# Tensor-engine program reordered so that matmuls on rounded (hi) parts start before the remainders (lo) are ready, with one attention query projection moved ahead of the first slot

A Trainium2 kernel in raw Bass, reviewed for correctness before it was run.

## The reference

~~~python
import numpy as np
import jax
import jax.numpy as jnp
def _softmax(x, axis=-1):
    return jax.nn.softmax(x, axis=axis)
def _gelu(x):
    return jax.nn.gelu(x, approximate=True)
def _silu(x):
    return jax.nn.silu(x)
def _sigmoid(x):
    return jax.nn.sigmoid(x)
def _layernorm(x, axis=-1, eps=1e-05):
    m = jnp.mean(x, axis=axis, keepdims=True)
    v = jnp.var(x, axis=axis, keepdims=True)
    return (x - m) / jnp.sqrt(v + eps)
def _scatter_add(tgt, idx, src, axis=0):
    return tgt.at[idx].add(src)
def _segment_sum(src, seg, n):
    return jax.ops.segment_sum(src, seg, n)
kernel_name = 'mk_macaron_d1_jaxref_r8_652b7c'
def setup_inputs(seed: int=0):
    np.random.seed(seed)
    _w = jnp.asarray
    def _L0_attn_setup():
        import jax, jax.numpy as jnp
        import numpy as np
        import math
        B, S, DM = (1, 256, 512)
        H, HKV, HD = (32, 8, 128)
        EPS = 1e-06
        NEG_INF = -1e+30
        def _alibi_slopes(n_heads: int) -> np.ndarray:
            start = 2 ** (-2 ** (-(math.log2(n_heads) - 3)))
            return np.array([start * start ** i for i in range(n_heads)], dtype=np.float32)
        def _rmsnorm(t, w):
            tf = t.astype(jnp.float32)
            inv = jax.lax.rsqrt(jnp.mean(tf * tf, axis=-1, keepdims=True) + EPS)
            return (tf * inv * w).astype(t.dtype)
        key = jax.random.key(seed)
        ks = jax.random.split(key, 5)
        std = 0.02
        return {'x': jax.random.normal(ks[0], (B, S, DM), dtype=jnp.float32), 'Wq': jax.random.normal(ks[1], (H * HD, DM), dtype=jnp.float32) * std, 'Wk': jax.random.normal(ks[2], (HKV * HD, DM), dtype=jnp.float32) * std, 'Wv': jax.random.normal(ks[3], (HKV * HD, DM), dtype=jnp.float32) * std, 'Wo': jax.random.normal(ks[4], (H * HD, DM), dtype=jnp.float32).T * (std / math.sqrt(2 * 32)), 'q_norm_w': jnp.ones((HD,), dtype=jnp.float32), 'k_norm_w': jnp.ones((HD,), dtype=jnp.float32)}
    _L0_attn_in = _L0_attn_setup()
    def _L0_ffn_setup():
        import jax, jax.numpy as jnp
        import numpy as np
        B, S, H, I, R = (4, 32, 512, 1792, 4)
        def _anemll_linear(x, w, su, sv):
            w_eff = w * (su @ sv)
            return jnp.einsum('bsh,oh->bso', x, w_eff)
        key = jax.random.key(seed)
        ks = jax.random.split(key, 10)
        sd = 0.02
        return {'x': jax.random.normal(ks[0], (B, S, H), dtype=jnp.float32), 'gate_w': jax.random.normal(ks[1], (I, H), dtype=jnp.float32) * sd, 'gate_su': jax.random.normal(ks[2], (I, R), dtype=jnp.float32) * 0.5, 'gate_sv': jax.random.normal(ks[3], (R, H), dtype=jnp.float32) * 0.5, 'up_w': jax.random.normal(ks[4], (I, H), dtype=jnp.float32) * sd, 'up_su': jax.random.normal(ks[5], (I, R), dtype=jnp.float32) * 0.5, 'up_sv': jax.random.normal(ks[6], (R, H), dtype=jnp.float32) * 0.5, 'down_w': jax.random.normal(ks[7], (H, I), dtype=jnp.float32) * sd, 'down_su': jax.random.normal(ks[8], (H, R), dtype=jnp.float32) * 0.5, 'down_sv': jax.random.normal(ks[9], (R, I), dtype=jnp.float32) * 0.5}
    _L0_ffn_in = _L0_ffn_setup()
    _d = {'L0_attn_x': _L0_attn_in['x'], 'L0_attn_Wq': _L0_attn_in['Wq'], 'L0_attn_Wk': _L0_attn_in['Wk'], 'L0_attn_Wv': _L0_attn_in['Wv'], 'L0_attn_Wo': _L0_attn_in['Wo'], 'L0_attn_q_norm_w': _L0_attn_in['q_norm_w'], 'L0_attn_k_norm_w': _L0_attn_in['k_norm_w'], 'L0_ffn_gate_w': _L0_ffn_in['gate_w'], 'L0_ffn_gate_su': _L0_ffn_in['gate_su'], 'L0_ffn_gate_sv': _L0_ffn_in['gate_sv'], 'L0_ffn_up_w': _L0_ffn_in['up_w'], 'L0_ffn_up_su': _L0_ffn_in['up_su'], 'L0_ffn_up_sv': _L0_ffn_in['up_sv'], 'L0_ffn_down_w': _L0_ffn_in['down_w'], 'L0_ffn_down_su': _L0_ffn_in['down_su'], 'L0_ffn_down_sv': _L0_ffn_in['down_sv']}
    _x0 = _d['L0_attn_x']
    _d['L0_attn_x'] = jax.random.normal(jax.random.fold_in(jax.random.key(seed), 1), (2, 512, 512), dtype=_x0.dtype)
    del _x0
    return _d
def reference(L0_attn_x, L0_attn_Wq, L0_attn_Wk, L0_attn_Wv, L0_attn_Wo, L0_attn_q_norm_w, L0_attn_k_norm_w, L0_ffn_gate_w, L0_ffn_gate_su, L0_ffn_gate_sv, L0_ffn_up_w, L0_ffn_up_su, L0_ffn_up_sv, L0_ffn_down_w, L0_ffn_down_su, L0_ffn_down_sv):
    def _L0_attn_ref(x, Wq, Wk, Wv, Wo, q_norm_w, k_norm_w):
        import jax, jax.numpy as jnp
        import numpy as np
        import math
        B, S, DM = (1, 256, 512)
        H, HKV, HD = (32, 8, 128)
        EPS = 1e-06
        NEG_INF = -1e+30
        def _alibi_slopes(n_heads: int) -> np.ndarray:
            start = 2 ** (-2 ** (-(math.log2(n_heads) - 3)))
            return np.array([start * start ** i for i in range(n_heads)], dtype=np.float32)
        def _rmsnorm(t, w):
            tf = t.astype(jnp.float32)
            inv = jax.lax.rsqrt(jnp.mean(tf * tf, axis=-1, keepdims=True) + EPS)
            return (tf * inv * w).astype(t.dtype)
        b, s, _ = x.shape
        G = H // HKV
        q = (x @ Wq.T).reshape(b, s, H, HD).transpose(0, 2, 1, 3)
        k = (x @ Wk.T).reshape(b, s, HKV, HD).transpose(0, 2, 1, 3)
        v = (x @ Wv.T).reshape(b, s, HKV, HD).transpose(0, 2, 1, 3)
        q = _rmsnorm(q, q_norm_w)
        k = _rmsnorm(k, k_norm_w)
        qg = q.reshape(b, HKV, G, s, HD)
        scores = jnp.einsum('bkgqd,bksd->bkgqs', qg, k) / math.sqrt(HD)
        slopes = jnp.asarray(_alibi_slopes(H)).reshape(HKV, G)
        pos = jnp.arange(s, dtype=jnp.float32)
        rel = pos[None, :] - pos[:, None]
        bias = jnp.where(rel > 0, NEG_INF, slopes[:, :, None, None] * rel)
        attn = jax.nn.softmax(scores + bias[None], axis=-1)
        out = jnp.einsum('bkgqs,bksd->bkgqd', attn, v)
        out = out.reshape(b, H, s, HD).transpose(0, 2, 1, 3).reshape(b, s, H * HD)
        return out @ Wo.T
    def _L0_ffn_ref(x, gate_w, gate_su, gate_sv, up_w, up_su, up_sv, down_w, down_su, down_sv):
        import jax, jax.numpy as jnp
        import numpy as np
        B, S, H, I, R = (4, 32, 512, 1792, 4)
        def _anemll_linear(x, w, su, sv):
            w_eff = w * (su @ sv)
            return jnp.einsum('bsh,oh->bso', x, w_eff)
        a = _anemll_linear(x, gate_w, gate_su, gate_sv)
        b = _anemll_linear(x, up_w, up_su, up_sv)
        d = jax.nn.silu(a) * b
        return _anemll_linear(d, down_w, down_su, down_sv)
    x = L0_attn_x
    x = x + 0.5 * _L0_ffn_ref(_layernorm(x, axis=-1), L0_ffn_gate_w, L0_ffn_gate_su, L0_ffn_gate_sv, L0_ffn_up_w, L0_ffn_up_su, L0_ffn_up_sv, L0_ffn_down_w, L0_ffn_down_su, L0_ffn_down_sv)
    x = x + _L0_attn_ref(_layernorm(x, axis=-1), L0_attn_Wq, L0_attn_Wk, L0_attn_Wv, L0_attn_Wo, L0_attn_q_norm_w, L0_attn_k_norm_w)
    x = x + 0.5 * _L0_ffn_ref(_layernorm(x, axis=-1), L0_ffn_gate_w, L0_ffn_gate_su, L0_ffn_gate_sv, L0_ffn_up_w, L0_ffn_up_su, L0_ffn_up_sv, L0_ffn_down_w, L0_ffn_down_su, L0_ffn_down_sv)
    return x
_drawn_inputs = setup_inputs
def setup_inputs(seed=0):
    import zlib
    import numpy as np
    out = dict(_drawn_inputs(seed))
    spreads = {'L0_attn_q_norm_w': (1.0, 0.2), 'L0_attn_k_norm_w': (1.0, 0.2)}
    factors = {}
    for name, (base, spread) in spreads.items():
        noise = np.random.default_rng([zlib.crc32(name.encode()), seed]).standard_normal(out[name].shape)
        drawn = base * np.exp(spread * noise) if base else spread * noise
        out[name] = jnp.asarray(drawn.astype(out[name].dtype))
    for name, factor in factors.items():
        out[name] = (out[name] * factor).astype(out[name].dtype)
    return out
~~~

## The kernel before

This version passed the check below.

Parts that the change does not touch are left out, as marked.

~~~python
import itertools
from collections import namedtuple
from contextlib import ExitStack
import numpy as np
import concourse.bass as bass
from concourse import mybir
F32, F32R, I32 = mybir.dt.float32, mybir.dt.float32r, mybir.dt.int32
ALU = mybir.AluOpType
ACT = mybir.ActivationFunctionType
AX = mybir.AxisListType
P = 128
BANKS = 8
B, S, DM = 2, 512, 512
KC = DM // P
TB = S // P
H, HKV, HD = 32, 8, 128
G = H // HKV
QW = G * HD
QKW = QW + HD
QKVW = QKW + HD
FI = 1792
R = 4
CH = 2
STACK = 2 * 4 * R
STEPS = FI // P // CH
KINDS = ("gu0", "gu1", "down")
NK = len(KINDS)
LN_EPS, RMS_EPS = 1e-5, 1e-6
MASKED = -1e30
NEWTONS = 3
ROOT_MAGIC = 1597463007.0
SLOPE0 = 2 ** -(2 ** -(np.log2(H) - 3))
assert abs(SLOPE0 ** G - 0.5) < 1e-12
COLS = dict(gu0=2 * DM, gu1=2 * DM, down=CH * DM)
START = dict(gu0=0, gu1=2 * DM, down=4 * DM)
FFN_W = 4 * DM + CH * DM
BLOCK = 2 * 2 * P
assert FFN_W == KC * QKVW and G * DM <= FFN_W
SEVEN = {1: ("a11", "b11", "y"), 2: ("a12", "b21", "x"), 6: ("s2", "t2", "y"), 5: ("s1", "t1", "z"),
         7: ("s3", "t3", "y"), 4: ("a22", "t4", "y"), 3: ("s4", "b22", "z")}
Y_BANKS, Z_BANKS = range(0, 2), range(2, 4)
PLAIN = (0, STEPS - 1), (0,)
A = ("a11", "a12", "a21", "a22")
MIXES = ("t1", "t2", "t3", "t4")
GATED = ((0, 0), (1, 1), (1, 0), (0, 1))
UNITS = HKV * B * TB
LEAD = 4
CHUNKS = KC + 2
AHEAD = CHUNKS - KC
Result = namedtuple("Result", "bank nth")
def build(nc, scaled, x, ffn_w, ffn_fac, ffn_fix, factor_lo, w_qkv, w_o, norm_w, out):
# ... lines 52 to 54 left out
    with ExitStack() as ctx:
        def sb(name, shape, dt=F32, stack=ctx):
            return stack.enter_context(nc.sbuf_tensor(name, [P, *shape], dt))
        def semaphore(name):
            return ctx.enter_context(nc.semaphore(name))
        full = [semaphore(f"full{i}") for i in range(BANKS)]
        evac = [semaphore(f"evac{i}") for i in range(BANKS)]
        banks = [ctx.enter_context(nc.psum_tensor(f"bank{i}", [P, 512], F32)) for i in range(BANKS)]
        x_in = [semaphore(f"x_in{t}") for t in range(B * TB)]
        fix_in, norm_in, x_out = semaphore("fix_in"), semaphore("norm_in"), semaphore("x_out")
        w_in = {k: semaphore(f"w_in_{k}") for k in (*KINDS, "qkv", "o")}
        w_out = {k: semaphore(f"w_out_{k}") for k in KINDS}
        fac_in = {k: semaphore(f"fac_in_{k}") for k in KINDS}
        fix_hi, fac_hi, ffn_hi, qkv_hi, o_hi = (semaphore(f"{n}_hi") for n in ("fix", "fac", "ffn", "qkv", "o"))
        xn_hi, d_hi_done, kT_hi_done, qT_hi_done, probT_hi_done, oT_hi_done = (
            semaphore(f"{n}_hi_done") for n in ("xn", "d", "kT", "qT", "probT", "oT"))
        rows_copied, v_hi_done, exp_done, prob_done = (semaphore(n) for n in ("rows_copied", "v_hi_done", "exp_done", "prob_done"))
        fix_lo, fac_lo, ffn_lo, qkv_lo, o_lo = (semaphore(f"{n}_lo") for n in ("fix", "fac", "ffn", "qkv", "o"))
        xn_pool_done = semaphore("xn_pool_done")
        squares_done, rows_normed, bias_done, q_scale_done, ident_done, zeroed = (
            semaphore(n) for n in ("squares_done", "rows_normed", "bias_done", "q_scale_done", "ident_done", "zeroed"))
        weights_mixed, whole_done = semaphore("weights_mixed"), semaphore("whole_done")
        mix_done, mix_hi_done, mix_lo_done, silu_done, product_done = (
            semaphore(n) for n in ("mix_done", "mix_hi_done", "mix_lo_done", "silu_done", "product_done"))
        xn_done, d_done, sums_done, root_done, ln_root_done, inverse_done, own = (
            semaphore(n) for n in ("xn_done", "d_done", "sums_done", "root_done", "ln_root_done", "inverse_done", "own"))
# ... lines 81 to 86 left out
        ROOTS = 2 * (G + 1)
# ... lines 88 to 96 left out
        LEFT, RIGHT = lo_rows[:, 0:1], lo_rows[:, 1:2]
# ... lines 98 to 135 left out
        prob = sb("prob", [G, S])
        probT_h, probT_l = sb("probT_h", [TB, G, P], F32R), sb("probT_l", [TB, G, P], F32R)
        oT_h, oT_l = sb("oT_h", [G, P], F32R), sb("oT_l", [G, P], F32R)
        sums = sb("sums", [2, G + 1])
        neg_top, total, inverse = (sb(n, [G]) for n in ("neg_top", "total", "inverse"))
        whole = bias[:, :, :].rearrange("p g c -> p (g c)").rearrange("p (k c) -> p k c", k=KC)
        room = [early_room, late_room]
        qkv_raw = late_room[0][:, 0:KC * QKVW].rearrange("p (k c) -> p k c", k=KC)
        o_raw = late_room[0][:, 0:G * DM].rearrange("p (k c) -> p k c", k=G)
        qkv_h, qkv_l = ([part[:, k * QKVW:(k + 1) * QKVW] for k in range(KC)] + [more[:, k, :] for k in range(AHEAD)]
                        for part, more in zip(late_room[1:], (ahead_h, ahead_l)))
        def unit(n):
            g, bi = divmod(n, B * TB)
            return g, *divmod(bi, TB)
        def seven(p, s):
            return s not in PLAIN[p]
        def gate_nth(p, s, c, b):
            return (p * STEPS + s) * CH * B + (GATED.index((c, b)) if seven(p, s) else b * CH + c)
        SCALES = [(0, kind) for kind in KINDS] + [(1, kind) for kind in KINDS] + [(2, "gu0"), (2, "gu1")]
        for s in range(2, STEPS - 1):
            SCALES += [(s + 1, "gu0"), (s + 1, "gu1"), (s, "down")]
        SCALES.append((STEPS - 1, "down"))
        SPLITS = []
        for p in range(2):
            SPLITS += [(p, 0, block) for block in (*A, "d0", "d1")] + [(p, 1, "a11"), (p, 1, "a12")]
            for s in range(1, STEPS):
                downs = [(p, s, "d0"), (p, s, "d1")]
# ... lines 163 to 165 left out
                SPLITS += [(p, s, block) for block in (("s1", "s2", "s3", "a22", "s4") if s == 1 else ("a22", "s2", "s1", "s3", "s4"))]
                after = [(p, s + 1, "a11"), (p, s + 1, "a12")] if s + 1 < STEPS else []
                SPLITS += downs + after if s == 1 else after + downs
                if after and not seven(p, s + 1):
                    SPLITS += [(p, s + 1, "a21"), (p, s + 1, "a22")]
        def split_nth(p, s, block):
            return SPLITS.index((p, s, block))
        def kind_of(block):
            return "down" if block[0] == "d" else "gu0" if block in ("a11", "a12") else "gu1"
        def place(p, block):
            raw, h, l = room[p]
            mixed, mixed_h, mixed_l, _ = more[p]
            if block[0] in "ad":
                at = ("a11", "a12", "a21", "a22", "d0", "d1").index(block)
                return tuple(t[:, at * BLOCK:(at + 1) * BLOCK] for t in (raw, h, l))
            m = int(block[1]) - 1
# ... lines 182 to 185 left out
        def sevens(p, s):
            return sum(seven(*at) for at in itertools.product(range(2), range(STEPS)) if at <= (p, s))
        def xn_nth(L, b, t):
            return (L * B + b) * TB + t
        XN_DVE = [(L, b, t) for L, b in ((0, 0), (0, 1), (1, 0), (1, 1), (2, 1)) for t in range(TB)]
        XN_POOL = [(2, 0, t) for t in range(TB)]
        LN_ORDER = [(0, 0, 0), (0, 1, 0), (1, 0, 0), (1, 1, 0), (2, 0, 0), (2, 1, 0)]
        MIX_ORDER = (0, 2, 1, 3)
        def mixed_tokens(p, at):
            return mixes[p][2][:, at, :, :]
        def probT_nth(n, j):
            turns = sum(unit(u)[2] + 1 for u in range(n))
            return turns + j
        results = {}
        def tensor_program():
            made, taken, rotation = [0] * BANKS, [0] * BANKS, [range(BANKS)]
            def result(*key, bank=None):
                if bank is None:
                    bank = min(rotation[0], key=lambda i: taken[i])
                made[bank] += 1
                taken[bank] = len(results) + 1
                r = results[key] = Result(bank, made[bank])
                if r.nth > 1:
                    pe.wait_ge(evac[r.bank], r.nth - 1)
                return r, banks[r.bank]
            def matmul3(bank, left, right, first, last, more=False):
                (lh, ll), (rh, rl) = left, right
                pe.matmul(bank, lh, rh, start=first, stop=False, skip_group_check=more)
                pe.matmul(bank, lh, rl, start=False, stop=False, skip_group_check=more)
                return pe.matmul(bank, ll, rh, start=False, stop=last, skip_group_check=more)
            def scale_weights(s, kind):
                pe.wait_ge(fac_lo, SCALES.index((s, kind)) + 1)
                if s == 0:
                    pe.wait_ge(fix_lo, 2 if kind == "down" else 1)
                for half in range(2):
                    r, bank = result("scale", s, kind, half)
                    if kind == "down":
                        last = pe.matmul(bank[:, :], fac_all[kind][:, half * P:(half + 1) * P], fix_all[:, DM:2 * DM],
                                         start=True, stop=True)
                    else:
                        for n in range(KC // 2):
                            k = half * (KC // 2) + n
                            last = pe.matmul(bank[:, n * 2 * P:(n + 1) * 2 * P], fix_all[:, k * P:(k + 1) * P], fac_all[kind][:, :],
                                             start=True, stop=True, skip_group_check=True)
                    last.then_inc(full[r.bank], 1)
            def turn_normed(L, b, blocks=range(TB)):
                for t in blocks:
                    if (L, b, t) in XN_POOL:
                        pe.wait_ge(xn_pool_done, XN_POOL.index((L, b, t)) + 1)
                    else:
                        pe.wait_ge(xn_done, XN_DVE.index((L, b, t)) + 1)
                    r, bank = result("xn", L, b, t)
                    for k in range(KC):
                        last = pe.transpose(bank[:, k * P:(k + 1) * P], xn[:, t, k * P:(k + 1) * P], ident[:, :])
                    last.then_inc(full[r.bank], 1)
            def gate_up(p, s, c, b, halves=(0, 1)):
                _, w_h, w_l = room[p]
                pe.wait_ge(ffn_lo, split_nth(p, s, A[2 * c + 1]) + 1)
                turned = results["xn", 2 * p, b, TB - 1]
                pe.wait_ge(evac[turned.bank], turned.nth)
                for half in halves:
                    r, bank = result("gate_up", p, s, c, b, half)
                    for k in range(KC):
                        w = START[KINDS[c]] + (2 * k + half) * P
                        w = slice(w, w + P)
                        tokens = slice(b * S, (b + 1) * S)
                        last = matmul3(bank[:, :], (w_h[:, w], w_l[:, w]), (xnT_hi[:, k, tokens], xnT_lo[:, k, tokens]),
                                       k == 0, k == KC - 1)
                    last.then_inc(full[r.bank], 1)
            def down(p, s, b, blocks=range(TB)):
                _, w_h, w_l = room[p]
                _, _, d_hi, d_lo = gated[p]
                pe.wait_ge(ffn_lo, split_nth(p, s, "d1") + 1)
                pe.wait_ge(d_done, max(gate_nth(p, s, c, b) for c in range(CH)) + 1)
                for t in blocks:
                    r, bank = result("down", p, s, b, t)
                    tokens = slice(t * P, (t + 1) * P)
                    for c in range(CH):
                        w = START["down"] + c * DM
                        w = slice(w, w + DM)
                        last = matmul3(bank[:, :], (d_hi[:, c, b, tokens], d_lo[:, c, b, tokens]), (w_h[:, w], w_l[:, w]),
                                       c == 0, c == CH - 1)
                    last.then_inc(full[r.bank], 1)
            def product(p, s, m):
                block, tokens, sum_in = SEVEN[m]
                _, w_h, w_l = place(p, block)
                pe.wait_ge(ffn_lo, split_nth(p, s, block) + 1)
                if tokens in MIXES:
                    at = MIXES.index(tokens)
                    pe.wait_ge(mix_lo_done, p * len(MIXES) + at + 1)
                    t_h, t_l = (t[:, at, :, :] for t in mixes[p][:2])
                else:
                    k, b = 2 * (int(tokens[1]) - 1), int(tokens[2]) - 1
                    t_h, t_l = (t[:, k:k + 2, b * S:(b + 1) * S] for t in (xnT_hi, xnT_lo))
                for half in range(2):
                    bank = {"x": None, "y": Y_BANKS[half], "z": Z_BANKS[half]}[sum_in]
                    r, bank = result("product", p, s, m, half, bank=bank)
                    for k in range(2):
                        w = slice((2 * k + half) * P, (2 * k + half + 1) * P)
                        last = matmul3(bank[:, :], (w_h[:, w], w_l[:, w]), (t_h[:, k, :], t_l[:, k, :]),
                                       k == 0 and m in (1, 2, 5), k == 1, True)
                    last.then_inc(full[r.bank], 1)
            def ffn_first(p):
                gate_up(p, 0, 1, 0)
                turn_normed(2 * p, 1)
                down(p, 0, 0)
                gate_up(p, 0, 0, 1)
                if p == 0:
                    scale_weights(1, "gu0")
                gate_up(p, 0, 1, 1)
                if p == 0:
                    scale_weights(1, "gu1")
                rotation[0] = range(4, BANKS)
            def ffn_second(p):
                product(p, 1, 1)
                product(p, 1, 2)
                down(p, 0, 1)
                if p == 0:
# ... lines 304 to 319 left out
                product(p, s, 6)
                if p == 0:
                    scale_weights(s + 1, "gu1")
                down(p, s - 1, 1)
                if p == 0:
                    scale_weights(s, "down")
                product(p, s, 5)
                product(p, s, 7)
                product(p, s, 4)
                product(p, s, 3)
            def ffn_last(p):
                if p == 0:
                    rotation[0] = range(BANKS)
                    gate_up(p, STEPS - 1, 0, 0, (0,))
                    down(p, STEPS - 2, 0)
                    gate_up(p, STEPS - 1, 0, 0, (1,))
                    down(p, STEPS - 2, 1)
                    scale_weights(STEPS - 1, "down")
                    gate_up(p, STEPS - 1, 1, 0)
                    gate_up(p, STEPS - 1, 0, 1, (0,))
                    down(p, STEPS - 1, 0)
                else:
                    down(p, STEPS - 1, 0)
                    down(p, STEPS - 1, 1)
            def from_ffn_to_attention():
                gate_up(0, STEPS - 1, 0, 1, (1,))
                gate_up(0, STEPS - 1, 1, 1)
                turn_normed(1, 0)
                down(0, STEPS - 1, 1)
                for n in range(LEAD):
                    project(n, "q")
                    project(n, "kv")
                    if n == 1:
                        turn_normed(1, 1, (0, 1))
                turn_rows(0)
                turn_normed(1, 1, (2, 3))
            def project(n, part):
                g, b, t = unit(n)
                cols = slice(0, QW) if part == "q" else slice(QW, QKVW)
                if g == 0:
                    turned = results["xn", 1, b, t]
                    pe.wait_ge(evac[turned.bank], turned.nth)
                tokens = slice(b * S + t * P, b * S + (t + 1) * P)
                r, bank = result(part, n)
                for k in range(KC):
                    if n % (B * TB) == 0:
                        pe.wait_ge(qkv_lo, g * KC + k + 1)
                    at = (g * KC + k) % CHUNKS
                    last = matmul3(bank[:, 0:cols.stop - cols.start], (xnT_hi[:, k, tokens], xnT_lo[:, k, tokens]),
                                   (qkv_h[at][:, cols], qkv_l[at][:, cols]), k == 0, k == KC - 1)
                last.then_inc(full[r.bank], 1)
            def turn_rows(n):
                pe.wait_ge(rows_normed, n + 1)
                r, bank = result("turn_q", n)
                for h in range(G):
                    last = pe.transpose(bank[:, h * P:(h + 1) * P], rows[:, n % LEAD, h, :], ident[:, :])
                last.then_inc(full[r.bank], 1)
                r, bank = result("turn_k", n)
                pe.transpose(bank[:, 0:P], rows[:, n % LEAD, G, :], ident[:, :]).then_inc(full[r.bank], 1)
            def scores(n):
                keys = (unit(n)[2] + 1) * P
                turned_q, turned_k = results["turn_q", n], results["turn_k", n]
                pe.wait_ge(evac[turned_q.bank], turned_q.nth)
                pe.wait_ge(evac[turned_k.bank], turned_k.nth)
                for h in range(G):
                    r, bank = result("scores", n, h)
                    last = matmul3(bank[:, 0:keys], (qT_h[:, h, :], qT_l[:, h, :]), (kT_h[:, 0:keys], kT_l[:, 0:keys]), True, True)
                    last.then_inc(full[r.bank], 1)
            def turn_probabilities(n):
                for j in range(unit(n)[2] + 1):
                    r, bank = result("turn_prob", n, j)
                    for h in range(G):
                        if j == 0:
                            pe.wait_ge(prob_done, n * G + h + 1)
                        last = pe.transpose(bank[:, h * P:(h + 1) * P], prob[:, h, j * P:(j + 1) * P], ident[:, :])
                    last.then_inc(full[r.bank], 1)
            def weigh_values(n):
                _, b, i = unit(n)
                values = results["kv", n]
                pe.wait_ge(evac[values.bank], values.nth)
                r, bank = result("values", n)
                for j in range(i + 1):
                    turned = results["turn_prob", n, j]
                    pe.wait_ge(evac[turned.bank], turned.nth)
                    last = matmul3(bank[:, :], (v_h[:, b, j, :], v_l[:, b, j, :]),
                                   (probT_h[:, j, :, :].rearrange("p h q -> p (h q)"), probT_l[:, j, :, :].rearrange("p h q -> p (h q)")),
                                   j == 0, j == i)
                last.then_inc(full[r.bank], 1)
            def project_out(n):
                g = unit(n)[0]
                weighed = results["values", n]
                pe.wait_ge(evac[weighed.bank], weighed.nth)
                r, bank = result("out", n)
                for h in range(G):
                    if n % (B * TB) == 0:
                        pe.wait_ge(o_lo, g * G + h + 1)
                    last = matmul3(bank[:, :], (oT_h[:, h, :], oT_l[:, h, :]), (o_h[:, h, :], o_l[:, h, :]), h == 0, h == G - 1)
                last.then_inc(full[r.bank], 1)
            def slot(n):
                scores(n)
                if n:
                    weigh_values(n - 1)
                if n + LEAD < UNITS:
                    project(n + LEAD, "q")
                if n + 1 < UNITS:
                    turn_rows(n + 1)
                if n + LEAD < UNITS:
                    project(n + LEAD, "kv")
                if n == UNITS - 1:
                    turn_normed(2, 0)
                if n:
                    project_out(n - 1)
                turn_probabilities(n)
            scale_weights(0, "gu0")
            pe.wait_ge(ident_done, 2)
            turn_normed(0, 0)
            scale_weights(0, "gu1")
            scale_weights(0, "down")
            gate_up(0, 0, 0, 0)
            ffn_first(0)
            ffn_second(0)
            for s in range(2, STEPS - 1):
                ffn_step(0, s)
            ffn_last(0)
            from_ffn_to_attention()
            for n in range(UNITS):
                slot(n)
            weigh_values(UNITS - 1)
            gate_up(1, 0, 0, 0, (0,))
            project_out(UNITS - 1)
            gate_up(1, 0, 0, 0, (1,))
            ffn_first(1)
            ffn_second(1)
            for s in range(2, STEPS - 0):
                ffn_step(1, s)
            ffn_last(1)
        def scalar_program():
            def load_first():
                for t in range(2, TB):
                    act.dma_start(xr[:, t, :], x_rows[t]).then_inc(x_in[t], 16)
                act.dma_start(lo_rows, factor_lo).then_inc(fix_in, 16)
                act.dma_start(fac_raw["gu0"], ffn_fac[0, 0]).then_inc(fac_in["gu0"], 16)
            def stack_factors(s, kind):
                act.wait_ge(fac_in[kind], 16 * (s + 1))
                if s:
                    r = results["scale", s - 1, kind, 1]
                    act.wait_ge(full[r.bank], r.nth)
                act.activation(fac[kind], fac_raw[kind], ACT.Copy, scale=LEFT if kind == "down" else RIGHT).then_inc(fac_hi, 1)
            def split(p, s, *blocks):
                for block in blocks:
                    raw, h, _ = place(p, block)
                    kind = kind_of(block)
                    if block[0] == "s":
                        act.wait_ge(weights_mixed, 4 * sevens(p, s) - 4 + int(block[1]))
                    elif p == 0:
# ... lines 475 to 479 left out
                    if s == 0:
                        r = results["kv", UNITS - 1] if p else None
                    elif kind == "down" and block[0] == "d":
                        r = results["down", p, s - 1, 1, TB - 1]
                    elif seven(p, s - 1):
# ... lines 485 to 488 left out
                    if r:
                        act.wait_ge(full[r.bank], r.nth)
                    act.copy(h, raw).then_inc(ffn_hi, 1)
            def turn_normed(L, b, blocks=range(TB)):
                for t in blocks:
                    r = results["xn", L, b, t]
                    cols = slice(b * S + t * P, b * S + (t + 1) * P)
                    act.wait_ge(full[r.bank], r.nth)
                    turned = banks[r.bank][:, :].rearrange("p (k c) -> p k c", k=KC)
                    if b and L != 1:
                        act.copy(whole[:, :, t * P:(t + 1) * P], turned)
                    act.copy(xnT_hi[:, :, cols], turned).then_inc(xn_hi, 1)
            def gate_up(p, s, c, b):
                gate(p, s, c, b)
# ... lines 503 to 508 left out
            def gated_hi(p, s, c, b):
                _, d, d_hi, _ = gated[p]
                up = results["gate_up", p, s, c, b, 1]
                act.wait_ge(evac[up.bank], up.nth)
                act.copy(d_hi[:, c, b, :], d[:, c, :]).then_inc(d_hi_done, 1)
            def partial_sum(p, s, m, half):
                r = results["product", p, s, m, half]
# ... lines 516 to 528 left out
            def product_hi(p, s, c, b):
                _, d, d_hi, _ = gated[p]
                at = GATED.index((c, b))
                if (c, b) == (1, 0):
                    r = results["product", p, s, 4, 1]
                    act.wait_ge(evac[r.bank], r.nth)
                else:
                    act.wait_ge(product_done, 3 * sevens(p, s) - 2 + min(at, 2))
                act.copy(d_hi[:, c, b, :], d[:, at % 2, :]).then_inc(d_hi_done, 1)
            def mix_hi(p, *ats):
                for at in ats:
                    act.wait_ge(mix_done, p * len(MIXES) + MIX_ORDER.index(at) + 1)
                    act.copy(mixes[p][0][:, at, :, :], mixed_tokens(p, at)).then_inc(mix_hi_done, 1)
            def ffn_first(p):
# ... lines 543 to 551 left out
                gated_hi(p, 0, 0, 1)
                split(p, 1, "a11", "a12")
                if p == 0:
                    stack_factors(2, "gu0")
# ... lines 556 to 639 left out
            def split_o(g, chunks):
# ... lines 641 to 644 left out
                for k in chunks:
                    act.copy(o_h[:, k, :], o_raw[:, k, :]).then_inc(o_hi, 1)
            def project_q(n):
                r = results["q", n]
                act.wait_ge(full[r.bank], r.nth)
                act.copy(rows[:, n % LEAD, 0:G, :], banks[r.bank][:, :].rearrange("p (h d) -> p h d", h=G)).then_inc(evac[r.bank], 1)
            def project_kv(n):
# ... lines 652 to 654 left out
                act.copy(rows[:, n % LEAD, G, :], banks[r.bank][:, 0:HD]).then_inc(rows_copied, 1)
                act.copy(v_h[:, b, t, :], banks[r.bank][:, HD:2 * HD]).then_inc(v_hi_done, 1)
            def turn_rows(n):
                g, _, t = unit(n)
# ... lines 659 to 682 left out
            def turn_probabilities(n):
                for j in range(unit(n)[2] + 1):
                    r = results["turn_prob", n, j]
                    act.wait_ge(full[r.bank], r.nth)
                    act.copy(probT_h[:, j, :, :], banks[r.bank][:, :].rearrange("p (h q) -> p h q", h=G)).then_inc(probT_hi_done, 1)
            def weigh_values(n):
                r = results["values", n]
                act.wait_ge(full[r.bank], r.nth)
                act.copy(oT_h[:, :, :], banks[r.bank][:, :].rearrange("p (h q) -> p h q", h=G)).then_inc(oT_hi_done, 1)
            def slot(n):
                g, at = divmod(n, B * TB)
# ... lines 694 to 720 left out
            act.wait_ge(zeroed, 1 + NK)
            act.activation(fix[:, 0:DM], fix_raw[:, 0:DM], ACT.Copy, scale=LEFT).then_inc(fix_hi, 1)
            stack_factors(0, "gu0")
            act.activation(fix[:, DM:2 * DM], fix_raw[:, DM:2 * DM], ACT.Copy, scale=RIGHT).then_inc(fix_hi, 1)
            stack_factors(0, "gu1")
            stack_factors(0, "down")
# ... lines 727 to 744 left out
        def vector_program():
# ... lines 746 to 766 left out
            def statistics(t):
                own_step(dve.bn_stats(stats[:, t, :], xr[:, t, :]))
            def normal_roots(L, b, blocks=range(TB)):
                own_wait()
                for t in blocks:
# ... lines 772 to 778 left out
                last.then_inc(ln_root_done, 1)
            def normalize(L, b, blocks=range(TB)):
                dve.wait_ge(ln_root_done, LN_ORDER.index((L, b, blocks[0])) + 1)
                for t in blocks:
                    if L or b:
# ... lines 784 to 787 left out
            def scale_weights(s, kind):
                raw = early_room[0]
                dve.wait_ge(w_in[kind], 16 * (s + 1))
                for half in range(2):
# ... lines 792 to 794 left out
                    dve.tensor_tensor(raw[:, cols], banks[r.bank][:, :], raw[:, cols], ALU.mult).then_inc(evac[r.bank], 1)
            def turn_normed(L, b, blocks=range(TB)):
                for t in blocks:
                    r = results["xn", L, b, t]
                    cols = slice(b * S + t * P, b * S + (t + 1) * P)
                    dve.wait_ge(xn_hi, xn_nth(L, b, t) + 1)
                    dve.tensor_tensor(xnT_lo[:, :, cols], banks[r.bank][:, :].rearrange("p (k c) -> p k c", k=KC),
                                      xnT_hi[:, :, cols].bitcast(F32), ALU.subtract).then_inc(evac[r.bank], 1)
            def gate_up(p, s, c, b):
                gated_up(p, s, c, b)
# ... lines 805 to 811 left out
            def gated_lo(p, s, c, b):
                _, d, d_hi, d_lo = gated[p]
                dve.wait_ge(d_hi_done, gate_nth(p, s, c, b) + 1)
                dve.tensor_tensor(d_lo[:, c, b, :], d[:, c, :], d_hi[:, c, b, :].bitcast(F32), ALU.subtract).then_inc(d_done, 1)
            def down(p, s, b, blocks=range(TB)):
                for t in blocks:
                    r = results["down", p, s, b, t]
# ... lines 819 to 824 left out
            def add_up(p, s, c, b, half):
# ... lines 826 to 829 left out
                if half == 0:
                    dve.wait_ge(d_done, (p * STEPS + s) * CH * B + at - 1)
                r = results["product", p, s, m, half]
                dve.wait_ge(evac[taken.bank], taken.nth)
# ... lines 834 to 836 left out
            def gated_product(p, s, c, b):
                silu, d, _, _ = gated[p]
                at = GATED.index((c, b))
                if (c, b) == (1, 0):
                    dve.wait_ge(d_done, (p * STEPS + s) * CH * B + at - 1)
                    gate, up = (results["product", p, s, 4, half] for half in range(2))
                    dve.wait_ge(evac[gate.bank], gate.nth)
# ... lines 844 to 850 left out
            def product_lo(p, s, c, b):
                _, d, d_hi, d_lo = gated[p]
                at = GATED.index((c, b))
                dve.wait_ge(d_hi_done, gate_nth(p, s, c, b) + 1)
                dve.tensor_tensor(d_lo[:, c, b, :], d[:, at % 2, :], d_hi[:, c, b, :].bitcast(F32), ALU.subtract).then_inc(d_done, 1)
            def added_product(p, s, c, b):
                add_up(p, s, c, b, 0)
# ... lines 858 to 1007 left out
            def turn_probabilities(n):
                for j in range(unit(n)[2] + 1):
                    r = results["turn_prob", n, j]
                    dve.wait_ge(probT_hi_done, probT_nth(n, j) + 1)
                    dve.tensor_tensor(probT_l[:, j, :, :], banks[r.bank][:, :].rearrange("p (h q) -> p h q", h=G),
                                      probT_h[:, j, :, :].bitcast(F32), ALU.subtract).then_inc(evac[r.bank], 1)
            def weigh_values(n):
                r = results["values", n]
                dve.wait_ge(oT_hi_done, n + 1)
                dve.tensor_tensor(oT_l[:, :, :], banks[r.bank][:, :].rearrange("p (h q) -> p h q", h=G), oT_h[:, :, :].bitcast(F32),
                                  ALU.subtract).then_inc(evac[r.bank], 1)
# ... lines 1019 to 1087 left out
        def pool_program():
            def rest(lo, raw, hi):
                return pool.tensor_tensor(lo, raw, hi.bitcast(F32), ALU.subtract)
            def stack_factors(s, kind):
                pool.wait_ge(fac_hi, SCALES.index((s, kind)) + 1)
                rest(fac[kind], fac_raw[kind], fac[kind]).then_inc(fac_lo, 1)
            def split(p, s, *blocks):
                for block in blocks:
                    raw, h, l = place(p, block)
                    pool.wait_ge(ffn_hi, split_nth(p, s, block) + 1)
                    rest(l, raw, h).then_inc(ffn_lo, 1)
            def mix_weights(p, s, first=True, second=True):
                if p == 0:
# ... lines 1101 to 1108 left out
                if s > 1:
                    pool.wait_ge(ffn_lo, split_nth(p, s - 1, "s4") + 1)
                a11, a12, a21, a22, s1, s2, s3, s4 = (place(p, block)[0] for block in (*A, "s1", "s2", "s3", "s4"))
                before = 4 * sevens(p, s) - 4
# ... lines 1113 to 1116 left out
                if second:
                    pool.tensor_tensor(s3, a11, a21, ALU.subtract).then_inc(weights_mixed, 1)
                    pool.wait_ge(weights_mixed, before + 2)
                    pool.tensor_tensor(s4, a12, s2, ALU.subtract).then_inc(weights_mixed, 1)
            def whole_tokens(p):
                if p == 0:
                    pool.wait_ge(xn_done, 2 * TB)
                else:
                    pool.wait_ge(d_done, gate_nth(1, 0, 1, 0) + 1)
                r = results["xn", 2 * p, 0, TB - 1]
                pool.wait_ge(evac[r.bank], r.nth)
# ... lines 1128 to 1142 left out
            def split_o(g, chunks):
                for k in chunks:
                    pool.wait_ge(o_hi, g * G + k + 1)
                    rest(o_l[:, k, :], o_raw[:, k, :], o_h[:, k, :]).then_inc(o_lo, 1)
            def square_rows(n):
                pool.wait_ge(rows_copied, n + 1)
# ... lines 1149 to 1222 left out
            pool.wait_ge(fix_hi, 1)
            rest(fix[:, 0:DM], fix_raw[:, 0:DM], fix[:, 0:DM]).then_inc(fix_lo, 1)
            stack_factors(0, "gu0")
            stack_factors(0, "gu1")
            pool.wait_ge(fix_hi, 2)
            rest(fix[:, DM:2 * DM], fix_raw[:, DM:2 * DM], fix[:, DM:2 * DM]).then_inc(fix_lo, 1)
            stack_factors(0, "down")
            split(0, 0, *A, "d0", "d1")
# ... lines 1231 to 1256 left out
        def sync_program():
# ... lines 1258 to 1261 left out
            def wait_for_room(p, s, kind):
                if kind == "gu0" and seven(p, s - 1):
                    sp.wait_ge(weights_mixed, 4 * sevens(p, s - 1))
                if kind != "gu0" or s - 1 <= 1:
                    sp.wait_ge(ffn_lo, split_nth(p, s - 1, {"gu0": "a12", "gu1": "a22", "down": "d1"}[kind]) + 1)
            def load_ffn(s, kind):
                if s:
# ... lines 1269 to 1290 left out
            def load_o(g):
                sp.wait_ge(qkv_lo, (g + 1) * KC)
                sp.dma_start(late_room[0][:, 0:G * DM], w_o[g]).then_inc(w_in["o"], 16)
            for t in range(2):
                sp.dma_start(xr[:, t, :], x_rows[t]).then_inc(x_in[t], 16)
# ... lines 1296 to 1356 left out
def kernel(**inputs):
# ... lines 1358 to 1371 left out
    four = lambda t: np.tile(t, (1, half // R, 1))
# ... lines 1373 to 1377 left out
    ffn_fix[:half, :DM], ffn_fix[half:, :DM] = (np.tile(a[f"ffn_{n}_sv"], (half // R, 1)) for n in ("gate", "up"))
    ffn_fix[:half, DM:] = np.tile(a["ffn_down_su"].T, (half // R, 1))
# ... lines 1380 to 1390 left out
    args = [nc.dram_tensor(name, v.shape, mybir.dt.from_np(v.dtype), kind="ExternalInput").ap() for name, v in arrays.items()]
    args.append(nc.dram_tensor("y", (B, S, DM), F32, kind="ExternalOutput").ap())
    scaled = nc.dram_tensor("scaled", (STEPS, P, FFN_W), F32, kind="Internal").ap()
# ... lines 1394 to 1396 left out
~~~

## The change

The kernel splits each fp32 operand into a hi part made by the scalar engine and a lo part made by the vector or pool engine, and sums three matmuls. Before the change the tensor engine waited for the lo part before any of the three. `first_gate_up`, `down`, `weigh_values` and `project_out` now issue the matmuls that need only the late operand's hi part after a wait on the scalar engine's counter, and wait for the lo part just before the matmuls that read it. The query projection of unit 4 also moves out of `slot(0)` to the end of `from_ffn_to_attention`, which gives the tensor engine work while the first score operands are finished.

~~~diff
--- before.py
+++ after.py
@@ -251,21 +251,45 @@
                         tokens = slice(b * S, (b + 1) * S)
                         last = matmul3(bank[:, :], (w_h[:, w], w_l[:, w]), (xnT_hi[:, k, tokens], xnT_lo[:, k, tokens]),
                                        k == 0, k == KC - 1)
                     last.then_inc(full[r.bank], 1)
+            def first_gate_up(p):
+                _, w_h, w_l = room[p]
+                two = [result("gate_up", p, 0, 0, 0, half) for half in range(2)]
+                pe.wait_ge(ffn_hi, split_nth(p, 0, "a12") + 1)
+                pe.wait_ge(xn_hi, xn_nth(2 * p, 0, TB - 1) + 1)
+                for part, (w_part, t_part) in enumerate(((w_h, xnT_hi), (w_h, xnT_lo), (w_l, xnT_hi))):
+                    if part == 1:
+                        turned = results["xn", 2 * p, 0, TB - 1]
+                        pe.wait_ge(evac[turned.bank], turned.nth)
+                    if part == 2:
+                        pe.wait_ge(ffn_lo, split_nth(p, 0, "a12") + 1)
+                    for half, (r, bank) in enumerate(two):
+                        for k in range(KC):
+                            w = START["gu0"] + (2 * k + half) * P
+                            last = pe.matmul(bank[:, :], w_part[:, w:w + P], t_part[:, k, 0:S],
+                                             start=part == 0 and k == 0, stop=part == 2 and k == KC - 1)
+                        if part == 2:
+                            last.then_inc(full[r.bank], 1)
             def down(p, s, b, blocks=range(TB)):
                 _, w_h, w_l = room[p]
                 _, _, d_hi, d_lo = gated[p]
                 pe.wait_ge(ffn_lo, split_nth(p, s, "d1") + 1)
-                pe.wait_ge(d_done, max(gate_nth(p, s, c, b) for c in range(CH)) + 1)
                 for t in blocks:
                     r, bank = result("down", p, s, b, t)
                     tokens = slice(t * P, (t + 1) * P)
+                    for nth, c in enumerate(sorted(range(CH), key=lambda c: gate_nth(p, s, c, b))):
+                        w = START["down"] + c * DM
+                        w = slice(w, w + DM)
+                        if t == blocks[0]:
+                            pe.wait_ge(d_hi_done, gate_nth(p, s, c, b) + 1)
+                        pe.matmul(bank[:, :], d_hi[:, c, b, tokens], w_h[:, w], start=nth == 0, stop=False)
+                        pe.matmul(bank[:, :], d_hi[:, c, b, tokens], w_l[:, w], start=False, stop=False)
+                    if t == blocks[0]:
+                        pe.wait_ge(d_done, max(gate_nth(p, s, c, b) for c in range(CH)) + 1)
                     for c in range(CH):
                         w = START["down"] + c * DM
-                        w = slice(w, w + DM)
-                        last = matmul3(bank[:, :], (d_hi[:, c, b, tokens], d_lo[:, c, b, tokens]), (w_h[:, w], w_l[:, w]),
-                                       c == 0, c == CH - 1)
+                        last = pe.matmul(bank[:, :], d_lo[:, c, b, tokens], w_h[:, w:w + DM], start=False, stop=c == CH - 1)
                     last.then_inc(full[r.bank], 1)
             def product(p, s, m):
                 block, tokens, sum_in = SEVEN[m]
                 _, w_h, w_l = place(p, block)
@@ -352,8 +376,9 @@
                     if n == 1:
                         turn_normed(1, 1, (0, 1))
                 turn_rows(0)
                 turn_normed(1, 1, (2, 3))
+                project(LEAD, "q")
             def project(n, part):
                 g, b, t = unit(n)
                 cols = slice(0, QW) if part == "q" else slice(QW, QKVW)
                 if g == 0:
@@ -397,30 +422,37 @@
                 _, b, i = unit(n)
                 values = results["kv", n]
                 pe.wait_ge(evac[values.bank], values.nth)
                 r, bank = result("values", n)
+                turned = [p_part[:, j, :, :].rearrange("p h q -> p (h q)") for j in range(i + 1) for p_part in (probT_h, probT_l)]
                 for j in range(i + 1):
-                    turned = results["turn_prob", n, j]
-                    pe.wait_ge(evac[turned.bank], turned.nth)
-                    last = matmul3(bank[:, :], (v_h[:, b, j, :], v_l[:, b, j, :]),
-                                   (probT_h[:, j, :, :].rearrange("p h q -> p (h q)"), probT_l[:, j, :, :].rearrange("p h q -> p (h q)")),
-                                   j == 0, j == i)
+                    pe.wait_ge(probT_hi_done, probT_nth(n, j) + 1)
+                    pe.matmul(bank[:, :], v_h[:, b, j, :], turned[2 * j], start=j == 0, stop=False)
+                    pe.matmul(bank[:, :], v_l[:, b, j, :], turned[2 * j], start=False, stop=False)
+                for j in range(i + 1):
+                    r_turned = results["turn_prob", n, j]
+                    pe.wait_ge(evac[r_turned.bank], r_turned.nth)
+                    last = pe.matmul(bank[:, :], v_h[:, b, j, :], turned[2 * j + 1], start=False, stop=j == i)
                 last.then_inc(full[r.bank], 1)
             def project_out(n):
                 g = unit(n)[0]
                 weighed = results["values", n]
-                pe.wait_ge(evac[weighed.bank], weighed.nth)
                 r, bank = result("out", n)
+                pe.wait_ge(oT_hi_done, n + 1)
                 for h in range(G):
                     if n % (B * TB) == 0:
                         pe.wait_ge(o_lo, g * G + h + 1)
-                    last = matmul3(bank[:, :], (oT_h[:, h, :], oT_l[:, h, :]), (o_h[:, h, :], o_l[:, h, :]), h == 0, h == G - 1)
+                    pe.matmul(bank[:, :], oT_h[:, h, :], o_h[:, h, :], start=h == 0, stop=False)
+                    pe.matmul(bank[:, :], oT_h[:, h, :], o_l[:, h, :], start=False, stop=False)
+                pe.wait_ge(evac[weighed.bank], weighed.nth)
+                for h in range(G):
+                    last = pe.matmul(bank[:, :], oT_l[:, h, :], o_h[:, h, :], start=False, stop=h == G - 1)
                 last.then_inc(full[r.bank], 1)
             def slot(n):
                 scores(n)
                 if n:
                     weigh_values(n - 1)
-                if n + LEAD < UNITS:
+                if n and n + LEAD < UNITS:
                     project(n + LEAD, "q")
                 if n + 1 < UNITS:
                     turn_rows(n + 1)
                 if n + LEAD < UNITS:
@@ -434,9 +466,9 @@
             pe.wait_ge(ident_done, 2)
             turn_normed(0, 0)
             scale_weights(0, "gu1")
             scale_weights(0, "down")
-            gate_up(0, 0, 0, 0)
+            first_gate_up(0)
             ffn_first(0)
             ffn_second(0)
             for s in range(2, STEPS - 1):
                 ffn_step(0, s)
~~~

## The check

The check is the build for the chip, then a run in the instruction-level simulator with its race detector on. The run must end, and the outputs must be finite and agree with the reference within bounds. The ways it can end:

A. it passes
B. a data race: two accesses to the same memory (SBUF, PSUM or DRAM) that nothing orders, a PSUM bank conflict among them
C. a semaphore race: a wait that different increments can meet, or an increment or clear that is not ordered with a wait and can change what the wait sees
D. deadlock or hang: instructions wait on each other for ever, whether the build finds the cycle, the simulator stops, or the run times out
E. NaN or inf turns up in an output or on the way
F. wrong values: finite, but they differ from the reference by more than the check allows
G. a read of memory that was never written or still holds another tile's data, or an access out of bounds
H. the build refuses the kernel: no space, an operand or instruction that the hardware rules do not allow, or a check of the builder such as low-precision accumulation
I. the chip stops the program with an error

## The review, before the run

**New hi waits.** Each must name a counter that rises once per write, in the order assumed.
- `d_hi_done`: `gated_hi` and `product_hi` each add one, and the vector engine already waits on `gate_nth(...) + 1`. In a seven-product step, b=0 has positions 0 and 2 (c=0, then 1) and b=1 has positions 1 and 3 (c=1, then 0). The `sorted` call follows this, and `start=nth == 0` follows the sorted order.
- `probT_hi_done`: one increment per (n, j), matching `probT_nth(n, j) + 1`.
- `oT_hi_done`: one per unit, matching `n + 1`.
- `xn_hi`: `xn_nth(0, 0, 3) + 1` is 4, after the four block copies.
- `ffn_hi`: a12 has index 1 in `SPLITS`, so the wait is for 2. Columns 0 to 1023 of gu0 are exactly a11 and a12.

All visible increments of these counters are on the scalar engine, so no wait can be met by another engine's increment.

**Lo reads.** `xnT_lo` follows the `evac` wait and `w_l` follows `ffn_lo` in `first_gate_up`. `d_lo` follows `d_done`. Each `probT_l[j]` follows its own turned bank's `evac`. `oT_l` follows `evac[weighed.bank]`. `down` keeps `ffn_lo` for d1 at the top, and `project_out` keeps `o_lo` per head before `o_l`.

**Overwrites.** Every function still raises `full` on its last matmul, and calls other than `project(LEAD, "q")` keep their place. The Trainium skill's TensorE page says matmuls start and complete in program order. `full` therefore still covers every read of `d_hi`, `probT_h`, `oT_h` and the weights. For example, `probT_h` for n+1 is written after `full` of `turn_prob(n+1, j)`, which follows `weigh_values(n)`.

**Accumulation.** Each bank gets one start and one stop, and the three products are unchanged. In `first_gate_up` two groups are open at once, in banks 2 and 3. The skill's PSUM page limits the clearing of written bits to the output's bank, so neither disturbs the other. These calls do not skip the group check. A check that counted open groups globally would object, but one kept per bank would not.

**Early bank claims.** By `first_gate_up` the results are scale (0, 1), xn (2 to 5), scale (6, 7), scale (0, 1). The halves take 2 and 3 and wait for xn blocks 0 and 1 to be evacuated, which does not depend on `gate_up`. In `down` and `project_out` the claim only moves ahead of waits that also had to be met before.

**Moved projection: least trusted.** The choice of least recently taken bank is a strict rotation of eight. Number turn_q0 0, turn_k0 1, xn 2 and 3, q4 4, scores(0) 5 to 8, turn_q1 9, turn_k1 10, kv4 11, turn_prob(0,0) 12. q4 reuses q2's bank; scores reuse those of kv2, q3, kv3 and turn_q0. Those four are evacuated early.

Result 12 now waits for q4's evacuation, so the scalar engine must run `project_q(4)` before its `turn_probabilities(0)`. That order is in omitted lines, but the old schedule implies it. In a slot with t=3, q is followed by turn_q, turn_k, kv, out and four turn_prob results. The fourth is eight results after q and needs q's bank. The reverse scalar order would already have deadlocked.

`project_q(4)` overwrites `rows[:, 0, 0:G, :]`; `turn_rows(0)` still precedes q4 on the tensor engine, so `full` covers that read. Its input xn (1,1,0) was turned at n == 1 and its `evac` is waited for. The g=0 weights are resident. `if n and n + LEAD < UNITS` drops exactly the duplicate.

**Numerics and shapes.** Only fp32 accumulation order changes. `turned[2 * j]` is the hi part and `turned[2 * j + 1]` the lo part. Operand shapes are unchanged and no buffer is added.

Chances: A 89%, B 3%, C 1%, D 3%, E 0.5%, F 1%, G 0.5%, H 1.5%, I 0.5%.

Forecast: A

## The result

The version passed the check. It also gave the right result on a Trainium2 chip.

## Which parts matter

Each of these was run through the same check:

- the change without its part at lines 259 to 267 (from `pe.wait_ge(d_done, max(gate_nth(p, s, c, b) for c in range(CH)) + 1)`) of the kernel before: passed the check
- the change without its part at lines 401 to 413 (from `for j in range(i + 1):`) of the kernel before: passed the check

## Why

The change moves waits inside four functions and moves one call. On an in-order engine that needs at least that each matmul still follows the write of its own operand, that each overwrite still follows the last read of what it replaces, and that the first write after each bank claim still follows the last read of that bank.

**Hi reads.** In `down` the order comes from `pe.wait_ge(d_hi_done, gate_nth(p, s, c, b) + 1)`. In a seven-product step `GATED` gives b=1 the positions 1 for c=1 and 3 for c=0, so `sorted` puts c=1 first there. The start flag is `nth == 0`. Had it been `c == 0`, the c=0 group would have cleared the bank's bits after the two c=1 hi products and overwritten them: wrong values with no wait violated, unless the group check refused the order first (not run). The first run with a part left out restores the old `down` and also passes, so the rest does not lean on the new one.

**Lo reads.** `d_done` and `evac[weighed.bank]` are still waited for before the first lo matmul, and each block's `evac[r_turned.bank]` before the lo matmul that reads that block. By the end of each function the tensor engine has made the waits that the old function made, so later overwrites stay ordered by `full`. In `weigh_values` the list runs j-major: `turned[2 * j]` is hi and `turned[2 * j + 1]` is lo. With the two comprehension loops swapped, the indices would pick other blocks wherever i is above 0 (not run).

**Banks read while others are written.** `weigh_values` may now write its bank while the vector engine still reads the first turned block, as it already might for the later blocks. For i=3, in every unit but the last, there are four `turn_prob` results and four `scores` results before `values`, so `values` takes the bank of `turn_prob(n, 0)`. The line in `result`, `pe.wait_ge(evac[r.bank], r.nth - 1)`, makes the first matmul wait for that read. With a smaller i the bank lies further back than any `turn_prob` of the same unit. In `first_gate_up` the claims are banks 2 and 3, which wait for xn blocks 0 and 1; blocks 2 and 3 lie in banks 4 and 5.

**Two open groups.** Both halves of `first_gate_up` are open at once without `skip_group_check`. They lie in different banks, and the version passed the check.

**The moved projection.** Counting from turn_q of unit 0 as result 0, q4 is result 4 and `turn_prob(0, 0)` is result 12, the same bank. That needs the scalar engine to copy q4 before it handles `turn_prob(0, 0)`. The scalar slot is partly left out, but at t=3 the fourth `turn_prob` already came eight results after q in the version before, which passed; that unit 0 has the same order is an inference that the new pass bears out. Other engines look banks up in `results`, so the shift reaches them. `if n and n + LEAD < UNITS` keeps unit 4 from being projected twice; without it `results["q", 4]` would be replaced and its first use never evacuated under that key (not run).

**What is not settled.** The second part left out, counted from the hunk header, covers the `weigh_values` loop and also the removal of the early `evac` wait in `project_out`. No run leaves out `first_gate_up` or the moved projection, so those rest on the whole passing and on reading. No timing is shown, so whether the change is faster is open.

## On a chip

A simulator pass alone does not settle what the chip does; the Trainium skill's PSUM page says that two engines on one bank and quadrant at once raise an error. Here the result also reports a right answer on a Trainium2 chip, but not how many runs or inputs that covers, and no speed.

## The review in hindsight

The forecast was right. Two steps decided it: checking each new hi wait against the counter's increment order, and numbering the results around the moved projection. The inference that "The reverse scalar order would already have deadlocked" was the strongest step, because it recovered an order in omitted lines from the version that passed.

One check was left unwritten, though nothing went wrong for want of it. For `weigh_values` the review checked the operands in SBUF and did not mention the banks. The change drops the wait on the first turned block's `evac` ahead of the first write to the `values` bank, and at i=3, the last unit apart, that bank is the one `turn_prob(n, 0)` used. The claim stands where it stood, and the wait inside `result` still orders that write after the read. "Those four are evacuated early" is likewise asserted rather than traced, and part of what would show it is left out above.

## What to carry to other kernels

When a wait for a whole operand is split into an early wait and a late one, check each matmul against the counter of the exact part it reads, and check that the function still ends with all the old waits made. Then count the PSUM banks again: work that starts earlier may write a bank that another engine still reads, and in this kernel it is the wait at the bank claim that keeps them apart. If the accumulation order is changed too, tie the start flag to the first matmul issued, not to an index. When a call is moved, number the results and see which later claim now needs its bank.
